# Order sums of the attention numerator moved from GpSimd adds to accumulating DMAs, with the Vector engine's step rescheduled around them

A Trainium2 kernel in raw Bass, reviewed for correctness before it was run.

## The reference

~~~python
import numpy as np
import jax
import jax.numpy as jnp
def _softmax(x, axis=-1):
    return jax.nn.softmax(x, axis=axis)
def _gelu(x):
    return jax.nn.gelu(x, approximate=True)
def _silu(x):
    return jax.nn.silu(x)
def _sigmoid(x):
    return jax.nn.sigmoid(x)
def _layernorm(x, axis=-1, eps=1e-05):
    m = jnp.mean(x, axis=axis, keepdims=True)
    v = jnp.var(x, axis=axis, keepdims=True)
    return (x - m) / jnp.sqrt(v + eps)
def _scatter_add(tgt, idx, src, axis=0):
    return tgt.at[idx].add(src)
def _segment_sum(src, seg, n):
    return jax.ops.segment_sum(src, seg, n)
kernel_name = 'mk_adaln_d1_jaxref_r4_c38039'
def setup_inputs(seed: int=0):
    np.random.seed(seed)
    _w = jnp.asarray
    def _L0_attn_setup():
        import jax, jax.numpy as jnp
        import numpy as np
        D_MODEL = 256
        N_HEADS = 16
        ORDER = 6
        P2 = 2 * ORDER - 1
        EPS_CLAMP = 1e-06
        EPS_DEN = 1e-07
        def _beta_np():
            j = np.arange(ORDER, dtype=np.float32)
            alpha = (j + 1.0) ** (-1.5)
            tail = np.flip(np.cumsum(np.flip(alpha)))
            beta = np.concatenate([np.zeros(1, np.float32), tail[1:].astype(np.float32), np.zeros(ORDER - 1, np.float32)])
            return beta / beta.sum()
        def _cheb(x):
            T = [jnp.ones_like(x), x]
            for _ in range(2, P2):
                T.append(2.0 * x * T[-1] - T[-2])
            return jnp.stack(T, axis=3)
        key = jax.random.key(seed)
        k1, k2, k3 = jax.random.split(key, 3)
        B, S, D = (2, 256, D_MODEL)
        x = jax.random.normal(k1, (B, S, D), dtype=jnp.float32)
        W_in = jax.random.normal(k2, (3 * D, D), dtype=jnp.float32) * 0.02
        W_out = jax.random.normal(k3, (D, D), dtype=jnp.float32) * 0.02
        return {'x': x, 'W_in': W_in, 'W_out': W_out}
    _L0_attn_in = _L0_attn_setup()
    def _L0_ffn_setup():
        import jax, jax.numpy as jnp
        import numpy as np
        E = 8
        K = 2
        key = jax.random.key(seed)
        ks = jax.random.split(key, 8)
        B, T, d = (4, 512, 256)
        h = 4 * d // E
        s = 0.02
        X = jax.random.normal(ks[0], (B, T, d), jnp.float32)
        routing_W = jax.random.normal(ks[1], (E, d), jnp.float32) * s
        expert_bias = jnp.zeros((E,), jnp.float32)
        sW1 = jax.random.normal(ks[2], (d, h), jnp.float32) * s
        sb1 = jnp.zeros((h,), jnp.float32)
        sW2 = jax.random.normal(ks[3], (h, d), jnp.float32) * s
        sb2 = jnp.zeros((d,), jnp.float32)
        rW1 = jax.random.normal(ks[4], (E, d, h), jnp.float32) * s
        rb1 = jnp.zeros((E, h), jnp.float32)
        rW2 = jax.random.normal(ks[5], (E, h, d), jnp.float32) * s
        rb2 = jnp.zeros((E, d), jnp.float32)
        return dict(X=X, routing_W=routing_W, expert_bias=expert_bias, sW1=sW1, sb1=sb1, sW2=sW2, sb2=sb2, rW1=rW1, rb1=rb1, rW2=rW2, rb2=rb2)
    _L0_ffn_in = _L0_ffn_setup()
    _L0_c = _w((lambda *s: np.random.randn(*s).astype(np.float32) * 0.05)(8, 256))
    _L0_wmod = _w((lambda *s: np.random.randn(*s).astype(np.float32) * 0.05)(256, 6 * 256) * 256 ** (-0.5))
    _d = {'L0_attn_x': _L0_attn_in['x'], 'L0_attn_W_in': _L0_attn_in['W_in'], 'L0_attn_W_out': _L0_attn_in['W_out'], 'L0_ffn_routing_W': _L0_ffn_in['routing_W'], 'L0_ffn_expert_bias': _L0_ffn_in['expert_bias'], 'L0_ffn_sW1': _L0_ffn_in['sW1'], 'L0_ffn_sb1': _L0_ffn_in['sb1'], 'L0_ffn_sW2': _L0_ffn_in['sW2'], 'L0_ffn_sb2': _L0_ffn_in['sb2'], 'L0_ffn_rW1': _L0_ffn_in['rW1'], 'L0_ffn_rb1': _L0_ffn_in['rb1'], 'L0_ffn_rW2': _L0_ffn_in['rW2'], 'L0_ffn_rb2': _L0_ffn_in['rb2'], 'L0_c': _L0_c, 'L0_wmod': _L0_wmod}
    _x0 = _d['L0_attn_x']
    _d['L0_attn_x'] = jax.random.normal(jax.random.fold_in(jax.random.key(seed), 1), (8, 1024, 256), dtype=_x0.dtype)
    del _x0
    return _d
def reference(L0_attn_x, L0_attn_W_in, L0_attn_W_out, L0_ffn_routing_W, L0_ffn_expert_bias, L0_ffn_sW1, L0_ffn_sb1, L0_ffn_sW2, L0_ffn_sb2, L0_ffn_rW1, L0_ffn_rb1, L0_ffn_rW2, L0_ffn_rb2, L0_c, L0_wmod):
    def _L0_attn_ref(x, W_in, W_out):
        import jax, jax.numpy as jnp
        import numpy as np
        D_MODEL = 256
        N_HEADS = 16
        ORDER = 6
        P2 = 2 * ORDER - 1
        EPS_CLAMP = 1e-06
        EPS_DEN = 1e-07
        def _beta_np():
            j = np.arange(ORDER, dtype=np.float32)
            alpha = (j + 1.0) ** (-1.5)
            tail = np.flip(np.cumsum(np.flip(alpha)))
            beta = np.concatenate([np.zeros(1, np.float32), tail[1:].astype(np.float32), np.zeros(ORDER - 1, np.float32)])
            return beta / beta.sum()
        def _cheb(x):
            T = [jnp.ones_like(x), x]
            for _ in range(2, P2):
                T.append(2.0 * x * T[-1] - T[-2])
            return jnp.stack(T, axis=3)
        B, S, D = x.shape
        H, Dh = (N_HEADS, D // N_HEADS)
        qkv = jnp.einsum('bsd,ed->bse', x, W_in)
        q, k, v = jnp.split(qkv, 3, axis=-1)
        q = q.reshape(B, S, H, Dh).transpose(0, 2, 1, 3)
        k = k.reshape(B, S, H, Dh).transpose(0, 2, 1, 3)
        v = v.reshape(B, S, H, Dh).transpose(0, 2, 1, 3)
        inv_sqrt_d = 1.0 / jnp.sqrt(jnp.float32(Dh))
        xq = jnp.clip(q * inv_sqrt_d, -1.0 + EPS_CLAMP, 1.0 - EPS_CLAMP)
        xk = jnp.clip(k * inv_sqrt_d, -1.0 + EPS_CLAMP, 1.0 - EPS_CLAMP)
        Tq = _cheb(xq)
        Tk = _cheb(xk)
        beta = jnp.asarray(_beta_np())
        Tv = Tk * v[:, :, :, None, :]
        kv_prefix = jnp.cumsum(Tv, axis=2)
        ks_prefix = jnp.cumsum(Tk.sum(axis=-1), axis=2)
        kv_beta = kv_prefix * beta[None, None, None, :, None]
        k_beta = ks_prefix * beta[None, None, None, :]
        num = (Tq * kv_beta).sum(axis=3)
        den = (Tq.sum(axis=-1) * k_beta).sum(axis=3)
        out_h = num / (den[..., None] + EPS_DEN)
        out = out_h.transpose(0, 2, 1, 3).reshape(B, S, H * Dh)
        return jnp.einsum('bsd,ed->bse', out, W_out)
    def _L0_ffn_ref(X, routing_W, expert_bias, sW1, sb1, sW2, sb2, rW1, rb1, rW2, rb2):
        import jax, jax.numpy as jnp
        import numpy as np
        E = 8
        K = 2
        B, T, d = X.shape
        shared = jax.nn.silu(X @ sW1 + sb1) @ sW2 + sb2
        logits = jnp.einsum('btd,ed->bte', X, routing_W) + expert_bias
        activation = jnp.sqrt(jax.nn.softplus(logits))
        top_vals, top_idx = jax.lax.top_k(activation, K)
        combine = jnp.sum(jax.nn.one_hot(top_idx, E, dtype=X.dtype) * top_vals[..., None], axis=-2)
        Xf = X.reshape(-1, d)
        cf = combine.reshape(-1, E)
        hdn = jax.nn.silu(jnp.einsum('nd,edh->enh', Xf, rW1) + rb1[:, None, :])
        y = jnp.einsum('enh,ehd->end', hdn, rW2) + rb2[:, None, :]
        routed = jnp.einsum('ne,end->nd', cf, y).reshape(B, T, d)
        return shared + routed
    x = L0_attn_x
    mod = (_silu(L0_c) @ L0_wmod).reshape(L0_c.shape[0], 6, 1, -1)
    sa, ca, ga, sb, cb, gb = (mod[:, 0], mod[:, 1], mod[:, 2], mod[:, 3], mod[:, 4], mod[:, 5])
    ga = (2 * (ga >= 0) - 1) * jnp.maximum(jnp.abs(ga), 0.25)
    gb = (2 * (gb >= 0) - 1) * jnp.maximum(jnp.abs(gb), 0.25)
    h = _layernorm(x, axis=-1) * (1 + ca) + sa
    x = x + ga * _L0_attn_ref(h, L0_attn_W_in, L0_attn_W_out)
    h = _layernorm(x, axis=-1) * (1 + cb) + sb
    x = x + gb * _L0_ffn_ref(h, L0_ffn_routing_W, L0_ffn_expert_bias, L0_ffn_sW1, L0_ffn_sb1, L0_ffn_sW2, L0_ffn_sb2, L0_ffn_rW1, L0_ffn_rb1, L0_ffn_rW2, L0_ffn_rb2)
    return x
_drawn_inputs = setup_inputs
def setup_inputs(seed=0):
    import zlib
    import numpy as np
    out = dict(_drawn_inputs(seed))
    spreads = {'L0_ffn_expert_bias': (0.0, 0.37),
     'L0_ffn_sb1': (0.0, 0.8),
     'L0_ffn_sb2': (0.0, 0.3),
     'L0_ffn_rb1': (0.0, 0.8),
     'L0_ffn_rb2': (0.0, 0.293)}
    factors = {'L0_attn_W_in': 8.0,
     'L0_attn_W_out': 8.0,
     'L0_ffn_sW1': 6.123,
     'L0_ffn_sW2': 5.803,
     'L0_ffn_rW1': 4.422,
     'L0_ffn_rW2': 4.147}
    for name, (base, spread) in spreads.items():
        noise = np.random.default_rng([zlib.crc32(name.encode()), seed]).standard_normal(out[name].shape)
        drawn = base * np.exp(spread * noise) if base else spread * noise
        out[name] = jnp.asarray(drawn.astype(out[name].dtype))
    for name, factor in factors.items():
        out[name] = (out[name] * factor).astype(out[name].dtype)
    return out
~~~

## The kernel before

This version passed the check below.

Parts that the change does not touch are left out, as marked.

~~~python
import concourse.bass as bass
from concourse import mybir
from contextlib import ExitStack
import math
import numpy as np
B, S, D = 8, 1024, 256
P = 128
KD = D // P
H, DH = 16, 16
E = 8
NE = E + 1
K = 2
HID = 4 * D // E
CT = 512
NT = CT // P
CB = S // CT
NC = B * CB
ORDER = 6
ND = ORDER - 1
CLIP = 1.0 - 1e-6
HPH = H // KD
QS = 32
SPL = 2 * (3 * E + 1)
LQ = 2 * QS
XS = 4
# ... lines 26 to 32 left out
GAMMA = chebyshev_weights()
# ... lines 34 to 39 left out
ROWS = head_rows()
CONSTS = {"ident": P, "headsum": 4 * QS, "densum": QS, "headsel": NT * KD * P, "kshift": 1, "rowmask": 2,
# ... lines 42 to 67 left out
def build(nc, x_d, w_in_d, w_out_d, rout_d, ebias_d, sw1_d, sb1_d, sw2_d, sb2_d,
          rw1_d, rb1_d, rw2_d, rb2_d, c_d, wmod_d, const_d, out_d):
    f32, f32r, bf16 = mybir.dt.float32, mybir.dt.float32r, mybir.dt.bfloat16
    ALU = mybir.AluOpType
    ACT = mybir.ActivationFunctionType
    AX = mybir.AxisListType
    EPS_LN, EPS_DEN = 1e-5, 1e-7
    ctx = ExitStack()
    with ctx:
        def sb(name, shape, dt=f32):
            return ctx.enter_context(nc.sbuf_tensor(name, shape, dt))
        def sem(name):
            return ctx.enter_context(nc.semaphore(name))
# ... lines 81 to 88 left out
        PC = ("-half", "half", "one", "eps", "1/D", "e")
# ... lines 90 to 104 left out
        gate_rows = nc.dram_tensor("gate_rows", [B, 2 * D], f32).ap()
# ... lines 106 to 118 left out
        NF = 18
# ... lines 120 to 139 left out
        NG = 3
# ... lines 141 to 174 left out
        tr = [ctx.enter_context(nc.psum_tensor(f"tr{k}", [P, CT], f32)) for k in range(2)]
        ring = [ctx.enter_context(nc.psum_tensor(f"ring{k}", [P, CT], f32)) for k in range(2)]
        cfb = ctx.enter_context(nc.psum_tensor("cfb", [P, CT], f32))
        misc = ctx.enter_context(nc.psum_tensor("misc", [P, CT], f32))
        acc = [ctx.enter_context(nc.psum_tensor(f"acc{k}", [P, 2, D], f32)) for k in range(2)]
        x_loaded = [sem(f"x_loaded{p}") for p in range(CB)]
        x1_stored = [sem(f"x1_stored{p}") for p in range(CB)]
        stored = [sem(f"stored{p}") for p in range(CB)]
        stats_ready = [sem(f"stats{n}_ready") for n in range(2)]
        mv_steps = [sem(f"mean_var{n}_steps") for n in range(2)]
        rstd_ready = [sem(f"rstd{n}_ready") for n in range(2)]
        norm_ready = [sem(f"normalised{n}") for n in range(2)]
        transposed = [sem(f"transposed{n}") for n in range(2)]
        high_ready = [sem(f"high{n}_ready") for n in range(2)]
        low_ready = [sem(f"low{n}_ready") for n in range(2)]
        ring_filled, ring_copied = sem("ring_filled"), sem("ring_copied")
        clipped = sem("clipped")
        squares = sem("squares")
        even_scaled = sem("q_even_scaled")
        odd_ready = sem("odd_ready")
        weighted = sem("values_weighted")
        weighted5 = sem("values_weighted_order_5")
        scanned = sem("prefix_sums")
        carried, kcarried = sem("carried"), sem("head_sums_carried")
        products = sem("order_products")
        added = sem("orders_added")
        numerator = sem("numerator")
        summed = sem("head_sums")
        ksum_ready, prod_ready = sem("key_prefix_sums"), sem("denominator_products")
        den_ready, den_eps, den_inv = sem("denominators"), sem("denominators_eps"), sem("denominators_inverse")
        inv_spread = sem("inverse_spread")
        attn_ready = sem("attention_ready")
        projected = sem("projected")
        wo_ready = sem("w_out_gated")
        x1_ready = sem("x1_ready")
        logits_ready, logT_ready, log_tok = sem("logits"), sem("logits_copied"), sem("logits_by_token")
        log_parts = sem("logit_parts")
        exp_ready, soft_steps = sem("exp_ready"), sem("softplus_steps")
        score_ready, cf_steps = sem("scores"), sem("combine_weight_steps")
        split_steps = sem("split_steps")
        split_T, cf_ready = sem("combine_transposed"), sem("combine_rows")
        cfb_ready, hidw_ready = sem("combine_spread"), sem("hidden_weighted")
        hidH_ready, hidL_ready = sem("hidden_high"), sem("hidden_low")
        expert_done = sem("expert_done")
        ffn_gated = sem("ffn_gated")
        NLOG, NSOFT, NCF, NSPLIT, NMV = 7, 13, 3, 7, 11
# ... lines 221 to 225 left out
        ALL = dict(norm=True, qkv=True, attn=True, second=True, ffn=True)
        def some(*names):
            return {k: k in names for k in ALL}
        FIRST = [(0, 0, some("norm", "qkv", "attn")), (0, 1, some("norm", "qkv", "attn", "second"))]
        LAST = [(B - 1, 0, some("qkv", "attn", "second", "ffn")), (B - 1, 1, some("attn", "second", "ffn")),
                (B, 0, some("second", "ffn")), (B, 1, some("ffn"))]
        RING = ["e0", "e1", "e2", "k0", "k1", "q0", "q1", "e3", "e4", "e5", "v0", "v1", "e6", "e7", "e8"]
        USES = len(RING)
        SPLIT = range(0, E, 2)
# ... lines 235 to 238 left out
        def ring_of(i, p, st):
            names = [u for u in RING if st["ffn" if u[0] == "e" else "qkv"]]
            if st["ffn"]:
                n = USES * CB * i + USES * p - 12
                if isinstance(i, int) and i == B:
                    n = USES * (B * CB - 1) - 12 + NE * (p + 1)
                bank = n % 2 if isinstance(i, int) else p % 2
            else:
                n, bank = 6 * (1 + number(i, p)), 0
            return {u: (n + k, (bank + k) % 2) for k, u in enumerate(names)}
        HALVES = ["k0", "k1", "q0", "q1", "v0", "v1"]
        CHUNK0 = {u: (k, k % 2) for k, u in enumerate(HALVES)}
        def ge(eng, s, value):
            if not isinstance(value, int) or value > 0:
                eng.wait_ge(s, value)
# ... lines 254 to 257 left out
        def col(t, i):
            return t[:, i:i + 1] if isinstance(i, int) else t[:, bass.ds(i, 1)]
        def gate(which):
            return gates[:, which:which + 1].to_broadcast([P, 2, D])
        def f(n):
            return feat[:, n]
        def k_(what, n):
            at = PC.index(what)
            return pool_c[:, at:at + 1].to_broadcast([P, n])
        def inv_std(pool, n, i, p):
            c = number(i, p)
            pool.wait_ge(stats_ready[n], c + 1)
            ge(pool, norm_ready[n], c)
            m0, m1, s0, s1 = (stats[:, n, :, k] for k in (1, 4, 2, 5))
            t = lambda k: ms[:, n, k]
            nc.gpsimd.tensor_tensor(t(0), m0, m1, ALU.add).then_inc(mv_steps[n], 1)
            nc.gpsimd.tensor_tensor(t(1), m0, m1, ALU.subtract).then_inc(mv_steps[n], 1)
            nc.gpsimd.tensor_tensor(t(2), s0, s1, ALU.add).then_inc(mv_steps[n], 1)
            pool.wait_ge(mv_steps[n], NMV * c + 3)
            nc.gpsimd.tensor_tensor(t(3), t(0), k_("half", NT), ALU.mult).then_inc(mv_steps[n], 1)
            nc.gpsimd.tensor_tensor(t(4), t(1), k_("half", NT), ALU.mult).then_inc(mv_steps[n], 1)
            nc.gpsimd.tensor_tensor(t(5), t(2), k_("1/D", NT), ALU.mult).then_inc(mv_steps[n], 1)
            pool.wait_ge(mv_steps[n], NMV * c + 6)
            nc.gpsimd.tensor_tensor(t(6), t(4), t(4), ALU.mult).then_inc(mv_steps[n], 1)
            nc.gpsimd.tensor_tensor(t(7), t(5), k_("eps", NT), ALU.add).then_inc(mv_steps[n], 1)
            pool.wait_ge(mv_steps[n], NMV * c + 8)
            nc.gpsimd.tensor_tensor(t(8), t(6), t(7), ALU.add).then_inc(mv_steps[n], 1)
            pool.wait_ge(mv_steps[n], NMV * c + 9)
            nc.gpsimd.tensor_tensor(t(9), t(8), k_("-half", NT), ALU.pow) \
                .then_inc(mv_steps[n], 1)
            nc.gpsimd.tensor_tensor(t(10), t(0), k_("-half", NT), ALU.mult).then_inc(mv_steps[n], 1)
            pool.wait_ge(mv_steps[n], NMV * c + 11)
            nc.gpsimd.tensor_tensor(t(11), t(10), t(9), ALU.mult).then_inc(rstd_ready[n], 1)
        def token_stats(dve, n, i, p):
# ... lines 292 to 327 left out
        with nc.Block() as block:
# ... lines 329 to 346 left out
            @block.gpsimd
            def _(pool):
                for n, what in enumerate(PC):
                    value = {"-half": -0.5, "half": 0.5, "one": 1.0, "eps": EPS_LN, "1/D": 1.0 / D, "e": math.e}[what]
# ... lines 351 to 355 left out
                nc.gpsimd.memset(blog[:, :], 0.0).then_inc(s_pow, 1)
                pool.wait_ge(s_pow, len(PC) + 5)
                for p in range(CB):
                    inv_std(pool, 0, 0, p)
# ... lines 360 to 398 left out
            def _(dve):
# ... lines 400 to 424 left out
                nc.vector.scalar_tensor_tensor(out=gfull[0:B], in0=gsign[0:B], scalar=-1.0, in1=gabs[0:B],
                                               op0=ALU.add, op1=ALU.mult).then_inc(s_g2, 1)
                dve.wait_ge(s_hi, 3)
                nc.vector.tensor_tensor(w2L[:, :, :], w2f, w2H[:, :, :].bitcast(f32), ALU.subtract)
# ... lines 429 to 479 left out
        def _(sp):
# ... lines 481 to 486 left out
            def step(i, p, gb, loads):
                if p == 0:
                    if loads or i < B:
                        ge(sp, wo_ready, i)
                        load_gate(i, 0)
                    if gb:
                        ge(sp, ffn_gated, 2 * number(i - 1, 0))
                        load_gate(i - 1, 1)
                if loads or i < B:
# ... lines 496 to 501 left out
                step(0, p, False, True)
            for p in range(CB):
                step(1, p, True, True)
            with sp.Fori(2, B - 2) as i:
                for p in range(CB):
                    step(i, p, True, True)
            for i in (B - 2, B - 1, B):
                for p in range(CB):
                    step(i, p, True, False)
            for p in range(CB):
                sp.wait_ge(x1_stored[p], 16 * B)
                sp.wait_ge(stored[p], 16 * B)
        @block.gpsimd
        def _(pool):
            g = nc.gpsimd
            def weigh_order_5(i, p):
                c = number(i, p)
                pool.wait_ge(odd_ready, 4 * c + 2)
                ge(pool, numerator, 2 * c)
                g.tensor_tensor(f(W + 4), f(KT5), f(V0), ALU.mult).then_inc(weighted5, 1)
            def add_orders(i, p, n):
                pool.wait_ge(products, ND * number(i, p) + 2 * n + 2)
                g.tensor_tensor(f(W + 2 * n), f(W + 2 * n), f(W + 2 * n + 1), ALU.add).then_inc(added, 1)
            def exps(i, p):
                c = number(i, p)
                pool.wait_ge(log_parts, NLOG * c + 4)
                ge(pool, soft_steps, NSOFT * c)
                g.tensor_tensor(best[:, U].rearrange("p t k -> p (t k)"), k_("e", NT * K),
                                best[:, NEG].rearrange("p t k -> p (t k)"), ALU.pow).then_inc(exp_ready, 1)
            def scores(i, p):
                c = number(i, p)
                pool.wait_ge(soft_steps, NSOFT * c + NSOFT)
                ge(pool, cf_steps, NCF * c)
                b = best[:, AC].rearrange("p t k -> p (t k)")
                g.tensor_tensor(b, best[:, PL].rearrange("p t k -> p (t k)"), k_("half", NT * K),
                                ALU.pow).then_inc(score_ready, 1)
            def split_weights(i, p):
                c = number(i, p)
                n = [0]
                def then(ins):
                    n[0] += 1
                    ins.then_inc(split_steps, 1)
                    pool.wait_ge(split_steps, NSPLIT * c + n[0])
                pool.wait_ge(cf_steps, NCF * c + NCF)
                ge(pool, split_T, c)
                cf = route[:, CF]
                def copy(out, in_):
# ... lines 549 to 559 left out
            def add_to_output(i, p):
                pool.wait_ge(x1_stored[p], 16 * (i + 1))
                pool.wait_ge(ffn_gated, 2 * number(i, p) + 2)
                g.dma_start(o_v[i, p], fin[:, :, :], accum_op=ALU.add).then_inc(stored[p], 16)
            def scale_wo(i):
                pool.wait_ge(gate_loaded[0], 16 * (i + 1))
                ge(pool, projected, 2 * number(i, 0))
                ga = gates[:, 0:1].to_broadcast([P, KD, D])
                g.tensor_tensor(wo_g[:, :, :], wo[:, :, :], ga, ALU.mult).then_inc(wo_ready, 1)
            def step(i, p, st):
                if st["second"]:
                    inv_std(pool, 1, *later(i, p, -1))
                if st["attn"]:
                    weigh_order_5(i, p)
                    if p == 0:
                        scale_wo(i)
                    add_orders(i, p, 0)
                if st["norm"]:
                    inv_std(pool, 0, *later(i, p, 2))
                if st["second"]:
                    exps(*later(i, p, -1))
                    scores(*later(i, p, -1))
                if st["attn"]:
                    add_orders(i, p, 1)
                if st["second"]:
                    split_weights(*later(i, p, -1))
                if st["ffn"]:
                    add_to_output(*later(i, p, -2))
            for i, p, st in FIRST:
                step(i, p, st)
            with pool.Fori(1, B - 1) as i:
                for p in range(CB):
                    step(i, p, ALL)
            for i, p, st in LAST:
                step(i, p, st)
        @block.scalar
        def _(act):
            a = nc.scalar
            def highs(n, i, p):
                c = number(i, p)
                for k in range(KD):
                    act.wait_ge(transposed[n], 2 * c + k + 1)
                    out = n1H[:, k] if n == 0 else n2H[:, p, k]
                    a.activation(out, tr[k][:, :], ACT.Copy,
                                 scale=col(mods[:, 2 * n + 1, k], i)).then_inc(high_ready[n], 1)
            def copy_qkv(i, p, use, half):
                at, bank = use[half]
                m = HALVES.index(half)
                act.wait_ge(ring_filled, at + 1)
                if m >= 4:
                    ge(act, weighted, (ND - 1) * number(i, p))
                    ge(act, weighted5, number(i, p))
                a.activation(feat[:, (K0 + p, Q0 + p, V0)[m // 2], m % 2], ring[bank][:, :], ACT.Identity,
                             bias=col(bqkv[:, (2, 3, 0, 1, 4, 5)[m]], i)).then_inc(ring_copied, 1)
            def square(i, p, q, which):
                c = number(i, p)
                x, s, qa, qb = ((K0 + p, KS, KA, KT5), (Q0 + p, QSQ, QA, QT5))[q]
                if which == 0:
                    act.wait_ge(clipped, 2 * c + q + 1)
                    if q == 0:
                        ge(act, summed, 2 * c)
                        ge(act, products, ND * c)
                    a.activation(f(s), f(x), ACT.Square).then_inc(squares, 1)
                else:
                    act.wait_ge(squares, 6 * c + 3 * q + 1)
                    a.activation(f((qa, qb)[which - 1]), f(s), ACT.Square,
# ... lines 626 to 632 left out
            def row_biases(i, use):
                if use:
                    act.wait_ge(ring_copied, use["e8"][0] + 1)
                a.activation(b1row[:, :], b1[:, i] if isinstance(i, int) else b1[:, bass.ds(i, 1)].rearrange("p a e -> p (a e)"),
                             ACT.Copy).then_inc(b1_row, 1)
            def hidden(i, p, use, e):
# ... lines 639 to 644 left out
            def hidden_high(i, p, use, e):
                if e == 0:
                    act.wait_ge(ring_copied, use["e0"][0] + 1)
                else:
                    act.wait_ge(hidw_ready, E * number(i, p) + e)
                a.activation(hidH[:, :], hid[:, e % NG], ACT.Copy).then_inc(hidH_ready, 1)
# ... lines 651 to 660 left out
            def step(i, p, st):
# ... lines 662 to 681 left out
                for half in HALVES[:4]:
                    copy(half)
                if second:
                    normalise_second(act, *prev)
                silu(3)
                high(2)
                if second:
                    highs(1, *prev)
                silu(4)
                if second:
                    copy_logits(*prev)
                if st["norm"]:
                    normalise_first(act, *later(i, p, 2))
# ... lines 695 to 706 left out
                if p == 1 and (not isinstance(i, int) or i < B):
                    row_biases(i, use if ffn else None)
                if second:
                    combine_rows(*prev)
            highs(0, 0, 0)
            normalise_first(act, 0, 1)
# ... lines 713 to 727 left out
        def _(dve):
            v = nc.vector
            def lows(n, i, p):
                c = number(i, p)
                for k in range(KD):
                    dve.wait_ge(high_ready[n], 2 * c + k + 1)
                    hi = n1H[:, k] if n == 0 else n2H[:, p, k]
                    out = n1L[:, k] if n == 0 else n2L[:, p, k]
                    v.scalar_tensor_tensor(out=out, in0=tr[k][:, :], scalar=col(mods[:, 2 * n + 1, k], i),
                                           in1=hi.bitcast(f32), op0=ALU.mult, op1=ALU.subtract).then_inc(low_ready[n], 1)
            def clip(i, p, use, q):
                dve.wait_ge(ring_copied, use[("k1", "q1")[q]][0] + 1)
                x = (K0, Q0)[q] + p
                v.tensor_scalar(f(x), f(x), CLIP, -CLIP, ALU.min, ALU.max).then_inc(clipped, 1)
            def odd(i, p, q):
                c = number(i, p)
                x, s, t3, t5 = ((K0 + p, KS, KT3, KT5), (Q0 + p, QSQ, QT3, QT5))[q]
                dve.wait_ge(squares, 6 * c + 3 * q + 3)
                if q == 0:
                    ge(dve, summed, 2 * c)
                v.scalar_tensor_tensor(out=f(t3), in0=f(s), scalar=-0.75, in1=f(x),
                                       op0=ALU.add, op1=ALU.mult).then_inc(odd_ready, 1)
                v.scalar_tensor_tensor(out=f(t5), in0=f(t5), scalar=-0.078125, in1=f(x),
                                       op0=ALU.add, op1=ALU.mult).then_inc(odd_ready, 1)
            ORDERS = (0, 1, 3, 2, 4)
            def weigh(i, p, j):
                c = number(i, p)
                n = ORDERS[j]
                val = f(V0)
                if j == 1:
                    ge(dve, projected, 2 * c)
                if j == 0:
                    v.tensor_tensor(f(W), f(K0 + p), val, ALU.mult).then_inc(weighted, 1)
                elif n == 1 or n == 3:
                    v.scalar_tensor_tensor(out=f(W + n), in0=f(KS if n == 1 else KA), scalar=-0.5 if n == 1 else -0.125,
                                           in1=val, op0=ALU.add, op1=ALU.mult).then_inc(weighted, 1)
                else:
                    dve.wait_ge(odd_ready, 4 * c + 1)
                    v.tensor_tensor(f(W + n), f(KT3), val, ALU.mult).then_inc(weighted, 1)
            def prefix(i, p, j):
                c = number(i, p)
                n = ORDERS[j]
                if n < 4:
                    dve.wait_ge(weighted, (ND - 1) * c + j + 1)
                else:
                    dve.wait_ge(weighted5, c + 1)
                if p:
                    dve.wait_ge(carried, ND * i + j + 1)
                for h in range(KD):
                    last = v.tensor_tensor_scan(feat[:, W + n, h], zero[:, 0:1].to_broadcast([P, CT]), feat[:, W + n, h],
                                                carry[:, n, h:h + 1] if p else 0.0, ALU.add, ALU.add)
                last.then_inc(scanned, 1)
                if p == 0:
                    dve.wait_ge(scanned, ND * c + j + 1)
                    v.tensor_copy(carry[:, n], feat[:, W + n, :, CT - 1]).then_inc(carried, 1)
            def order_product(i, p, j):
                c = number(i, p)
                n = ORDERS[j]
                w = f(W + n)
                dve.wait_ge(scanned, ND * c + j + 1)
                if p == 0:
                    dve.wait_ge(carried, ND * i + j + 1)
                if n in (1, 3):
                    dve.wait_ge(even_scaled, 2 * c + (n + 1) // 2)
                    v.tensor_tensor(w, w, f(QSQ if n == 1 else QA), ALU.mult).then_inc(products, 1)
                else:
                    if n:
                        dve.wait_ge(odd_ready, 4 * c + 2 + n // 2)
                    v.scalar_tensor_tensor(out=w, in0=w, scalar=GAMMA[n], in1=f((Q0 + p, 0, QT3, 0, QT5)[n]),
                                           op0=ALU.mult, op1=ALU.mult).then_inc(products, 1)
            def den_key_sums(i, p):
                c = number(i, p)
                dve.wait_ge(summed, 2 * c + 1)
                ge(dve, log_parts, NLOG * c)
                if p:
                    dve.wait_ge(kcarried, i + 1)
                v.tensor_tensor_scan(prod[:, :], cv["kshift"].to_broadcast([P, CT]), tr[0][:, :],
                                     kcarry[:, :] if p else 0.0, ALU.add, ALU.add).then_inc(ksum_ready, 1)
            def den_products(i, p):
                c = number(i, p)
                dve.wait_ge(summed, 2 * c + 2)
                dve.wait_ge(ksum_ready, c + 1)
                if p == 0:
                    v.tensor_copy(kcarry[:, :], prod[:, CT - 1:CT]).then_inc(kcarried, 1)
                    dve.wait_ge(kcarried, i + 1)
                v.tensor_tensor(prod[:, :], tr[1][:, :], prod[:, :], ALU.mult).then_inc(prod_ready, 1)
            def invert(i, p):
                c = number(i, p)
                dve.wait_ge(den_ready, c + 1)
                v.tensor_scalar(denom[:, 0], misc[:, 0:P], EPS_DEN, None, ALU.add).then_inc(den_eps, 1)
                dve.wait_ge(den_eps, c + 1)
                v.reciprocal(denom[:, 1], denom[:, 0]).then_inc(den_inv, 1)
            def finish_numerator(i, p):
                c = number(i, p)
                dve.wait_ge(products, ND * c + ND)
                dve.wait_ge(added, 2 * c + 1)
                v.tensor_tensor(f(W), f(W), f(W + 4), ALU.add).then_inc(numerator, 1)
                dve.wait_ge(numerator, 2 * c + 1)
                dve.wait_ge(added, 2 * c + 2)
                v.tensor_tensor(f(W), f(W), f(W + 2), ALU.add).then_inc(numerator, 1)
            def divide(i, p):
                c = number(i, p)
                dve.wait_ge(numerator, 2 * c + 2)
                for k in range(KD):
                    dve.wait_ge(inv_spread, 2 * c + k + 1)
                    v.tensor_tensor(attn[:, k], feat[:, W, k], tr[k][:, :], ALU.mult).then_inc(attn_ready, 1)
            def residual(i, p):
                c = number(i, p)
                ge(dve, x1_stored[p], 16 * i)
                for h in range(2):
                    dve.wait_ge(projected, 2 * c + h + 1)
                    v.tensor_tensor(x1[:, p, 2 * h:2 * h + 2], tr[h][:, :].rearrange("p (t d) -> p t d", t=2),
                                    xin_of(i, p)[:, 2 * h:2 * h + 2], ALU.add).then_inc(x1_ready, 1)
            def logit_parts(i, p):
                c = number(i, p)
                at = NLOG * c
                dve.wait_ge(log_tok, c + 1)
                ge(dve, cf_steps, NCF * c)
                terms = misc.rearrange("p (t q e) -> p t e q", t=NT, q=P // QS)[:, :, 0:E, 0:LQ // QS]
                lg = route[:, L_]
                v.tensor_reduce(lg, terms, AX.X, ALU.add).then_inc(log_parts, 1)
                others = lg.unsqueeze(2).to_broadcast([P, NT, E, E])
                own = lg.unsqueeze(3).to_broadcast([P, NT, E, E])
# ... lines 851 to 863 left out
                dve.wait_ge(log_parts, at + 6)
                v.tensor_reduce(route[:, RANK], pair, AX.X, ALU.add).then_inc(log_parts, 1)
            def softplus(i, p):
                c = number(i, p)
                at = NSOFT * c
                b = lambda k: best[:, k]
                dve.wait_ge(exp_ready, c + 1)
                ge(dve, score_ready, c)
                v.tensor_scalar(b(DN), b(U), 2.0, None, ALU.add).then_inc(soft_steps, 1)
                dve.wait_ge(soft_steps, at + 1)
                v.reciprocal(b(RC), b(DN)).then_inc(soft_steps, 1)
# ... lines 875 to 878 left out
                dve.wait_ge(soft_steps, at + 4)
                v.tensor_scalar(b(PL), b(Z2), 2.0 / 15, 2.0 / 13, ALU.mult, ALU.add).then_inc(soft_steps, 1)
                dve.wait_ge(soft_steps, at + 5)
                v.tensor_tensor(b(PL), b(PL), b(Z2), ALU.mult).then_inc(soft_steps, 1)
                for k, m in enumerate((11, 9, 7, 5, 3)):
                    dve.wait_ge(soft_steps, at + 6 + k)
                    v.scalar_tensor_tensor(out=b(PL), in0=b(PL), scalar=2.0 / m, in1=b(Z2),
                                           op0=ALU.add, op1=ALU.mult).then_inc(soft_steps, 1)
                dve.wait_ge(soft_steps, at + 11)
                v.scalar_tensor_tensor(out=b(PL), in0=b(PL), scalar=2.0, in1=b(Z),
                                       op0=ALU.add, op1=ALU.mult).then_inc(soft_steps, 1)
                dve.wait_ge(soft_steps, at + 12)
                v.tensor_tensor(b(PL), b(PL), b(MX), ALU.add).then_inc(soft_steps, 1)
            def combine_weights(i, p):
                c = number(i, p)
                dve.wait_ge(score_ready, c + 1)
                ge(dve, split_steps, NSPLIT * c)
                for k in range(K):
                    v.scalar_tensor_tensor(out=route[:, (C0, C1)[k]], in0=route[:, RANK], scalar=float(k),
                                           in1=best[:, AC, :, k:k + 1].to_broadcast([P, NT, E]),
                                           op0=ALU.is_equal, op1=ALU.mult).then_inc(cf_steps, 1)
                dve.wait_ge(cf_steps, NCF * c + 2)
                v.tensor_tensor(route[:, CF], route[:, C0], route[:, C1], ALU.add).then_inc(cf_steps, 1)
            def weigh_hidden(i, p, use, e):
                c = number(i, p)
# ... lines 904 to 909 left out
            def output(i, p):
                c = number(i, p)
                dve.wait_ge(expert_done, NE * c + NE)
                dve.wait_ge(gate_loaded[1], 16 * (i + 1))
                ge(dve, stored[1 - p], 16 * (i + p))
                for h in range(2):
                    v.tensor_tensor(fin[:, 2 * h:2 * h + 2], acc[h][:, :, :], gate(1), ALU.mult).then_inc(ffn_gated, 1)
            def step(i, p, st):
                use = ring_of(i, p, st)
                nxt, prev, exp, after2 = later(i, p, 1), later(i, p, -1), later(i, p, -2), later(i, p, 2)
                norm, qkv, attn_, second, ffn = (st[k] for k in ("norm", "qkv", "attn", "second", "ffn"))
                def expert(e):
                    if ffn:
                        weigh_hidden(*exp, use, e)
                def low(e):
                    if ffn:
                        hidden_low(*exp, e)
                if second:
                    residual(*prev)
                    token_stats(dve, 1, *prev)
                if attn_:
                    odd(i, p, 1)
                low(0)
                if qkv:
                    lows(0, *nxt)
                expert(1)
                if attn_:
                    weigh(i, p, 0)
                    weigh(i, p, 1)
                    prefix(i, p, 0)
                    weigh(i, p, 2)
                expert(2)
                if attn_:
                    prefix(i, p, 1)
                low(2)
                if second:
                    lows(1, *prev)
                if attn_:
                    order_product(i, p, 0)
                    order_product(i, p, 1)
                expert(3)
                if norm:
                    token_stats(dve, 0, *after2)
                if attn_:
                    weigh(i, p, 3)
                    prefix(i, p, 2)
                if qkv:
                    clip(*nxt, use, 0)
                    clip(*nxt, use, 1)
                if second:
                    logit_parts(*prev)
                expert(4)
                if attn_:
                    den_key_sums(i, p)
                    den_products(i, p)
                low(4)
                if second:
                    softplus(*prev)
                if attn_:
                    prefix(i, p, 3)
                expert(5)
                if attn_:
                    order_product(i, p, 2)
                    order_product(i, p, 3)
                    invert(i, p)
                expert(6)
                if second:
                    combine_weights(*prev)
                low(6)
                if attn_:
                    prefix(i, p, 4)
                expert(7)
                if attn_:
                    order_product(i, p, 4)
                expert(8)
                if attn_:
                    finish_numerator(i, p)
                    divide(i, p)
                if ffn:
                    output(*exp)
                if qkv:
                    odd(*nxt, 0)
            def low_weights():
                nc.vector.tensor_tensor(w1L[:, 0], w1f[0], w1H[:, 0].bitcast(f32), ALU.subtract).then_inc(late_weights, 1)
                nc.vector.tensor_tensor(w1L[:, 1:NE], w1f_routed, w1H[:, 1:NE].bitcast(f32),
                                        ALU.subtract).then_inc(late_weights, 1)
                dve.wait_ge(in_r2, 8 * 16)
                nc.vector.tensor_copy(r2[:, :], r2f[0:SPL, :]).then_inc(s_r2, 1)
                dve.wait_ge(s_r2, 1)
                nc.vector.tensor_tensor(r2l[0:SPL, :], r2f[0:SPL, :], r2[:, :].bitcast(f32), ALU.subtract).then_inc(s_r2, 1)
                nc.vector.tensor_scalar(r2h[0:SPL, :], r2[:, :].bitcast(f32), cv["rowmask"][0:SPL, 0:1], None,
                                        ALU.mult).then_inc(s_r2, 1)
                dve.wait_ge(s_r2, 3)
                nc.vector.scalar_tensor_tensor(out=r2[:, :], in0=r2l[0:SPL, :], scalar=cv["rowmask"][0:SPL, 1:2],
                                               in1=r2h[0:SPL, :], op0=ALU.mult, op1=ALU.add).then_inc(s_r2, 1)
                nc.vector.tensor_copy(cfsel[:, :, :], cfself[0:SPL // 2, :].rearrange("p (e m) -> p e m", e=E)).then_inc(late_weights, 1)
            def biases_out():
                dve.wait_ge(late_products, 1)
                v.tensor_tensor(b1.rearrange("p b m -> p m b"), cfb[:, 0:NE * B].rearrange("p (m b) -> p m b", m=NE),
                                b1T.unsqueeze(2).to_broadcast([P, NE, B]), ALU.add).then_inc(late_biases, 1)
                v.tensor_scalar(blog[0:E, :], cfb[0:E, 128:128 + B], eb[0:E, :], None, ALU.add).then_inc(late_biases, 1)
            lows(0, 0, 0)
            low_weights()
# ... lines 1013 to 1029 left out
        def _(pe):
            mm = nc.tensor.matmul
            def transposes(n, i, p, behind_norm=False):
                c = number(i, p)
                pe.wait_ge(norm_ready[n], c + 1)
                if behind_norm:
                    pe.wait_ge(low_ready[0], 2 * (c + 3))
                else:
                    ge(pe, x1_ready, 2 * (c - 1 if n == 0 else c + 1))
                for k in range(KD):
                    for t in range(NT):
# ... lines 1041 to 1049 left out
            def project(i, p, use, half):
# ... lines 1051 to 1053 left out
                at, bank = use[half]
                ge(pe, ring_copied, at - 1)
                w = (2, 3, 0, 1, 4, 5)[HALVES.index(half)]
                cols = slice(w * P, (w + 1) * P)
                split_product(ring[bank][:, :], [winH[:, k, cols] for k in range(KD)],
# ... lines 1059 to 1162 left out
            def step(i, p, st):
                use = ring_of(i, p, st)
                nxt, prev, exp = later(i, p, 1), later(i, p, -1), later(i, p, -2)
                qkv, attn_, second, ffn = st["qkv"], st["attn"], st["second"], st["ffn"]
                def expert(e):
                    if ffn:
                        if e + 2 < NE:
# ... lines 1170 to 1233 left out
_INS = ['L0_attn_x', 'L0_attn_W_in', 'L0_attn_W_out', 'L0_ffn_routing_W', 'L0_ffn_expert_bias', 'L0_ffn_sW1',
        'L0_ffn_sb1', 'L0_ffn_sW2', 'L0_ffn_sb2', 'L0_ffn_rW1', 'L0_ffn_rb1', 'L0_ffn_rW2', 'L0_ffn_rb2', 'L0_c',
        'L0_wmod']
def kernel(**inputs):
# ... lines 1238 to 1241 left out
    for name in _INS:
        a = np.ascontiguousarray(inputs[name])
        arrays[f"in_{name}"] = a
        args.append(nc.dram_tensor(f"in_{name}", a.shape, mybir.dt.from_np(a.dtype), kind="ExternalInput").ap())
    a = constants()
    arrays["in_constants"] = a
    args.append(nc.dram_tensor("in_constants", a.shape, mybir.dt.float32, kind="ExternalInput").ap())
    args.append(nc.dram_tensor("out", (B, S, D), mybir.dt.float32, kind="ExternalOutput").ap())
# ... lines 1250 to 1253 left out
~~~

## The change

The numerator sums five weighted order products per chunk. Two of those adds ran on GpSimd and two on the Vector engine. This version does three of them as SBUF-to-SBUF accumulating DMAs, each with its own completion semaphore, so the Vector engine keeps only the last add. The scan order becomes 0, 1, 3, 4, 2 so that the pairs for the DMAs are ready early. The Vector engine's step is rearranged so that the DMA latency hides under expert work, statistics, softplus and the denominator.

~~~diff
--- before.py
+++ after.py
@@ -196,9 +196,9 @@
         weighted5 = sem("values_weighted_order_5")
         scanned = sem("prefix_sums")
         carried, kcarried = sem("carried"), sem("head_sums_carried")
         products = sem("order_products")
-        added = sem("orders_added")
+        added = [sem(f"orders_added{n}") for n in range(3)]
         numerator = sem("numerator")
         summed = sem("head_sums")
         ksum_ready, prod_ready = sem("key_prefix_sums"), sem("denominator_products")
         den_ready, den_eps, den_inv = sem("denominators"), sem("denominators_eps"), sem("denominators_inverse")
@@ -516,13 +516,19 @@
             g = nc.gpsimd
             def weigh_order_5(i, p):
                 c = number(i, p)
                 pool.wait_ge(odd_ready, 4 * c + 2)
-                ge(pool, numerator, 2 * c)
+                ge(pool, numerator, c)
                 g.tensor_tensor(f(W + 4), f(KT5), f(V0), ALU.mult).then_inc(weighted5, 1)
             def add_orders(i, p, n):
-                pool.wait_ge(products, ND * number(i, p) + 2 * n + 2)
-                g.tensor_tensor(f(W + 2 * n), f(W + 2 * n), f(W + 2 * n + 1), ALU.add).then_inc(added, 1)
+                c = number(i, p)
+                if n < 2:
+                    pool.wait_ge(products, ND * c + 2 * n + 2)
+                else:
+                    pool.wait_ge(added[0], 16 * c + 16)
+                    pool.wait_ge(added[1], 16 * c + 16)
+                into, of = ((W, W + 1), (W + 4, W + 3), (W, W + 4))[n]
+                g.dma_start(f(into), f(of), accum_op=ALU.add).then_inc(added[n], 16)
             def exps(i, p):
                 c = number(i, p)
                 pool.wait_ge(log_parts, NLOG * c + 4)
                 ge(pool, soft_steps, NSOFT * c)
@@ -575,13 +581,15 @@
                         scale_wo(i)
                     add_orders(i, p, 0)
                 if st["norm"]:
                     inv_std(pool, 0, *later(i, p, 2))
+                if st["attn"]:
+                    add_orders(i, p, 1)
                 if st["second"]:
                     exps(*later(i, p, -1))
                     scores(*later(i, p, -1))
                 if st["attn"]:
-                    add_orders(i, p, 1)
+                    add_orders(i, p, 2)
                 if st["second"]:
                     split_weights(*later(i, p, -1))
                 if st["ffn"]:
                     add_to_output(*later(i, p, -2))
@@ -748,12 +756,13 @@
                 v.scalar_tensor_tensor(out=f(t3), in0=f(s), scalar=-0.75, in1=f(x),
                                        op0=ALU.add, op1=ALU.mult).then_inc(odd_ready, 1)
                 v.scalar_tensor_tensor(out=f(t5), in0=f(t5), scalar=-0.078125, in1=f(x),
                                        op0=ALU.add, op1=ALU.mult).then_inc(odd_ready, 1)
-            ORDERS = (0, 1, 3, 2, 4)
+            ORDERS = (0, 1, 3, 4, 2)
+            BY_WEIGHT = (0, 1, 3, 2)
             def weigh(i, p, j):
                 c = number(i, p)
-                n = ORDERS[j]
+                n = BY_WEIGHT[j]
                 val = f(V0)
                 if j == 1:
                     ge(dve, projected, 2 * c)
                 if j == 0:
@@ -767,9 +776,9 @@
             def prefix(i, p, j):
                 c = number(i, p)
                 n = ORDERS[j]
                 if n < 4:
-                    dve.wait_ge(weighted, (ND - 1) * c + j + 1)
+                    dve.wait_ge(weighted, (ND - 1) * c + BY_WEIGHT.index(n) + 1)
                 else:
                     dve.wait_ge(weighted5, c + 1)
                 if p:
                     dve.wait_ge(carried, ND * i + j + 1)
@@ -819,16 +828,13 @@
                 v.reciprocal(denom[:, 1], denom[:, 0]).then_inc(den_inv, 1)
             def finish_numerator(i, p):
                 c = number(i, p)
                 dve.wait_ge(products, ND * c + ND)
-                dve.wait_ge(added, 2 * c + 1)
-                v.tensor_tensor(f(W), f(W), f(W + 4), ALU.add).then_inc(numerator, 1)
-                dve.wait_ge(numerator, 2 * c + 1)
-                dve.wait_ge(added, 2 * c + 2)
+                dve.wait_ge(added[2], 16 * c + 16)
                 v.tensor_tensor(f(W), f(W), f(W + 2), ALU.add).then_inc(numerator, 1)
             def divide(i, p):
                 c = number(i, p)
-                dve.wait_ge(numerator, 2 * c + 2)
+                dve.wait_ge(numerator, c + 1)
                 for k in range(KD):
                     dve.wait_ge(inv_spread, 2 * c + k + 1)
                     v.tensor_tensor(attn[:, k], feat[:, W, k], tr[k][:, :], ALU.mult).then_inc(attn_ready, 1)
             def residual(i, p):
@@ -947,44 +953,45 @@
                 if attn_:
                     order_product(i, p, 0)
                     order_product(i, p, 1)
                 expert(3)
+                if attn_:
+                    prefix(i, p, 2)
+                    order_product(i, p, 2)
+                    prefix(i, p, 3)
+                expert(4)
+                if attn_:
+                    order_product(i, p, 3)
+                low(4)
+                if second:
+                    logit_parts(*prev)
                 if norm:
                     token_stats(dve, 0, *after2)
                 if attn_:
+                    den_key_sums(i, p)
+                    den_products(i, p)
                     weigh(i, p, 3)
-                    prefix(i, p, 2)
+                if second:
+                    softplus(*prev)
+                expert(5)
+                if attn_:
+                    prefix(i, p, 4)
                 if qkv:
                     clip(*nxt, use, 0)
                     clip(*nxt, use, 1)
-                if second:
-                    logit_parts(*prev)
-                expert(4)
-                if attn_:
-                    den_key_sums(i, p)
-                    den_products(i, p)
-                low(4)
-                if second:
-                    softplus(*prev)
-                if attn_:
-                    prefix(i, p, 3)
-                expert(5)
-                if attn_:
-                    order_product(i, p, 2)
-                    order_product(i, p, 3)
+                expert(6)
+                if attn_:
                     invert(i, p)
-                expert(6)
+                low(6)
+                if attn_:
+                    order_product(i, p, 4)
+                expert(7)
                 if second:
                     combine_weights(*prev)
-                low(6)
-                if attn_:
-                    prefix(i, p, 4)
-                expert(7)
-                if attn_:
-                    order_product(i, p, 4)
+                if attn_:
+                    finish_numerator(i, p)
                 expert(8)
                 if attn_:
-                    finish_numerator(i, p)
                     divide(i, p)
                 if ffn:
                     output(*exp)
                 if qkv:
~~~

## The check

The check is the build for the chip, then a run in the instruction-level simulator with its race detector on. The run must end, and the outputs must be finite and agree with the reference within bounds. The ways it can end:

A. it passes
B. a data race: two accesses to the same memory (SBUF, PSUM or DRAM) that nothing orders, a PSUM bank conflict among them
C. a semaphore race: a wait that different increments can meet, or an increment or clear that is not ordered with a wait and can change what the wait sees
D. deadlock or hang: instructions wait on each other for ever, whether the build finds the cycle, the simulator stops, or the run times out
E. NaN or inf turns up in an output or on the way
F. wrong values: finite, but they differ from the reference by more than the check allows
G. a read of memory that was never written or still holds another tile's data, or an access out of bounds
H. the build refuses the kernel: no space, an operand or instruction that the hardware rules do not allow, or a check of the builder such as low-precision accumulation
I. the chip stops the program with an error

## The review, before the run

**Accumulating DMAs (new path).**
- Issue from GpSimd is right: the Trainium skill's DMA page allows accumulation only on the software path, and `add_to_output` already uses it.
- `added[0]` does W += W+1 after `products` reaches 5c+2, so orders 0 and 1 are done.
- `added[1]` does W+4 += W+3 after 5c+4. With the new `ORDERS`, those four products are orders 0, 1, 3 and 4. Safe.
- `added[2]` does W += W+4 after both earlier DMAs report `16 * c + 16`. The skill's DMA page warns that an accumulate reads its destination and writes it later, so this wait is needed and is present.
- Each semaphore has one DMA in flight. The next `added[0]` or `added[1]` follows GpSimd's own wait. The next `added[2]` follows products that the Vector engine makes after `finish_numerator` waited on the last one. The largest value is 256.

**Reuse of W..W+4.**
- `weigh_order_5` rewrites W+4 after `ge(pool, numerator, c)`. `numerator` now rises once per chunk, after `added[2]` has read W+4. Safe.
- W+1 and W+3 are rewritten by the Vector engine only after it waited on `added[2]`, which covers the other two. `divide` waits for `numerator` c+1. Safe.

**Counts after the reorder.**
- `weighted` keeps its order through `BY_WEIGHT`; `prefix` asks for index+1, so order 2 asks for 4c+4. Safe.
- `carried` and `scanned` go by j. `odd_ready` and `even_scaled` go by n. Both are consistent.
- `den_key_sums` still follows `logit_parts`.
- `clip` runs later, but ACT's first square of the next chunk already waits for all 5 products of the current chunk. `clip` still precedes the last product. No new cycle there.

**Queue order across engines: the least trusted place.** ACT and PE order are unchanged, while the Vector engine's order moved a lot. `token_stats(dve, 0, *after2)` used to sit between `expert(3)` and `expert(4)`. It now comes after `low(4)` and `logit_parts(*prev)`.

The relevant ACT order is `silu(4)`, `copy_logits`, `normalise_first(act, *later(i, p, 2))`, then lines left out. `hidden_high` for expert 4 waits on `hidw_ready` at 8c+4, which needs `silu(4)` first. No `high(4)` appears between `silu(4)` and `normalise_first`, so it must lie in the omitted lines after `normalise_first`.

Trace of step (1, 0), the first with both `norm` and `ffn` set; exp is (0, 0) and after2 is (2, 0), chunk 4:
- The Vector engine finishes `expert(4)` and `order_product(i, p, 3)`, then stops in `low(4)`. `hidden_low` needs the high half of expert 4. Its body is not shown, but the low half is the hidden value minus `hidH`, so it must wait on `hidH_ready`.
- ACT stops in `normalise_first` for chunk 4, before `high(4)`. It needs `rstd_ready[0]` at 5 and only chunks 0 to 3 have been supplied.
- GpSimd has issued `add_orders(i, p, 0)` and stops in `inv_std(pool, 0, ...)` on `pool.wait_ge(stats_ready[n], c + 1)`, that is 5.
- The increment to 5 comes from `token_stats(dve, 0, *after2)`, queued behind `low(4)` on the Vector engine.

The cycle is Vector, ACT, GpSimd, Vector, and no in-order queue can step past its wait. The old order called `token_stats` before `expert(4)`, so the cycle was absent. Steps (0, 0) and (0, 1) escape because `low` does nothing without `ffn`.

A second tight place is `weigh(i, p, 3)`, now behind `den_products`. ACT's copy of v0 and v1 waits for it, so PE must issue the head sums before it needs those ring banks back. That PE code is not shown.

**Numerics and space.** The sums are the same in fp32 with another association. There are two extra semaphores and no new buffer.

Chances: A 6%, B 4%, C 1%, D 84%, E 1%, F 1%, G 1%, H 2%, I 0%.

Forecast: D.

## The result

The version deadlocked.

~~~text
DeadlockException: Deadlock detected!
simulate(): machine quiescent with 41 timeline(s) still parked — deadlock:
  core 0 I-2183: parked on SemWait { wait: SyncWait { sync_type: semaphore, id: 160, ant_name: Some("hidden_high"), wait_mode: sem_ge_imm, wait_value: Some(3), wait_reg: None }, receive_overhead_ns: 7 }
  core 0 I-2185: parked on DeviceAcquire { device: Engine { engine: DVE, component: WAIT_STAGE }, role: OTHER, parts: DeviceParts { mask: 65535, mode: 0 } }
  core 0 I-319: parked on SemWait { wait: SyncWait { sync_type: semaphore, id: 146, ant_name: Some("x1_ready"), wait_mode: sem_ge_imm, wait_value: Some(6), wait_reg: None }, receive_overhead_ns: 0 }
  core 0 I-4348: parked on DeviceAcquire { device: Engine { engine: PE, component: WAIT_STAGE }, role: OTHER, parts: DeviceParts { mask: 65535, mode: 0 } }
  core 0 I-4348: parked on SemWait { wait: SyncWait { sync_type: semaphore, id: 121, ant_name: Some("ring_copied"), wait_mode: sem_ge_imm, wait_value: Some(28), wait_reg: None }, receive_overhead_ns: 29 }
  core 0 I-4349: parked on DeviceAcquire { device: Engine { engine: PE, component: WAIT_STAGE }, role: OTHER, parts: DeviceParts { mask: 65535, mode: 0 } }
  core 0 I-4350: parked on DeviceAcquire { device: Engine { engine: PE, component: WAIT_STAGE }, role: OTHER, parts: DeviceParts { mask: 65535, mode: 0 } }
  core 0 I-4351: parked on DeviceAcquire { device: Engine { engine: PE, component: WAIT_STAGE }, role: OTHER, parts: DeviceParts { mask: 65535, mode: 0 } }
  core 0 I-4352: parked on DeviceAcquire { device: Engine { engine: PE, component: WAIT_STAGE }, role: OTHER, parts: DeviceParts { mask: 65535, mode: 0 } }
  core 0 I-4353: parked on DeviceAcquire { device: Engine { engine: PE, component: WAIT_STAGE }, role: OTHER, parts: DeviceParts { mask: 65535, mode: 0 } }
  core 0 I-4355: parked on DeviceAcquire { device: Engine { engine: PE, component: WAIT_STAGE }, role: OTHER, parts: DeviceParts { mask: 65535, mode: 0 } }
  core 0 I-4356: parked on DeviceAcquire { device: Engine { engine: PE, component: WAIT_STAGE }, role: OTHER, parts: DeviceParts { mask: 65535, mode: 0 } }
  core 0 I-4364: parked on DeviceAcquire { device: Engine { engine: PE, component: WAIT_STAGE }
~~~

## The repair

A later version passed the same check. Against the failing version:

~~~diff
--- before.py
+++ after.py
@@ -192,18 +192,19 @@
         squares = sem("squares")
         even_scaled = sem("q_even_scaled")
         odd_ready = sem("odd_ready")
         weighted = sem("values_weighted")
         weighted5 = sem("values_weighted_order_5")
         scanned = sem("prefix_sums")
         carried, kcarried = sem("carried"), sem("head_sums_carried")
         products = sem("order_products")
         added = [sem(f"orders_added{n}") for n in range(3)]
+        sum_begun = sem("order_sums_begun")
         numerator = sem("numerator")
         summed = sem("head_sums")
         ksum_ready, prod_ready = sem("key_prefix_sums"), sem("denominator_products")
         den_ready, den_eps, den_inv = sem("denominators"), sem("denominators_eps"), sem("denominators_inverse")
         inv_spread = sem("inverse_spread")
         attn_ready = sem("attention_ready")
         projected = sem("projected")
         wo_ready = sem("w_out_gated")
         x1_ready = sem("x1_ready")
@@ -521,18 +522,19 @@
                 g.tensor_tensor(f(W + 4), f(KT5), f(V0), ALU.mult).then_inc(weighted5, 1)
             def add_orders(i, p, n):
                 c = number(i, p)
                 if n < 2:
                     pool.wait_ge(products, ND * c + 2 * n + 2)
                 else:
                     pool.wait_ge(added[0], 16 * c + 16)
                     pool.wait_ge(added[1], 16 * c + 16)
                 into, of = ((W, W + 1), (W + 4, W + 3), (W, W + 4))[n]
+                pool.sem_inc(sum_begun, 1)
                 g.dma_start(f(into), f(of), accum_op=ALU.add).then_inc(added[n], 16)
             def exps(i, p):
                 c = number(i, p)
                 pool.wait_ge(log_parts, NLOG * c + 4)
                 ge(pool, soft_steps, NSOFT * c)
                 g.tensor_tensor(best[:, U].rearrange("p t k -> p (t k)"), k_("e", NT * K),
                                 best[:, NEG].rearrange("p t k -> p (t k)"), ALU.pow).then_inc(exp_ready, 1)
             def scores(i, p):
                 c = number(i, p)
@@ -950,28 +952,29 @@
                 low(2)
                 if second:
                     lows(1, *prev)
                 if attn_:
                     order_product(i, p, 0)
                     order_product(i, p, 1)
                 expert(3)
                 if attn_:
                     prefix(i, p, 2)
+                if norm:
+                    token_stats(dve, 0, *after2)
+                if attn_:
                     order_product(i, p, 2)
                     prefix(i, p, 3)
                 expert(4)
                 if attn_:
                     order_product(i, p, 3)
                 low(4)
                 if second:
                     logit_parts(*prev)
-                if norm:
-                    token_stats(dve, 0, *after2)
                 if attn_:
                     den_key_sums(i, p)
                     den_products(i, p)
                     weigh(i, p, 3)
                 if second:
                     softplus(*prev)
                 expert(5)
                 if attn_:
                     prefix(i, p, 4)
~~~

## Which parts matter

Each of these was run through the same check:

- only the part of the repair at lines 201 to 201 (from `numerator = sem("numerator")`) of the failing version: deadlocked, as before
- only the part of the repair at lines 959 to 959 (from `order_product(i, p, 2)`) of the failing version: failed with a data race ("RaceCondition: Single-core race (core 0) / WRITE(stats) without proper synchronization with prior op READ(stats) which is Pool instruction #45, but this WRITE is only synchronized with Pool instructions through #41. / Prior Instruction I-444 :  PL TensorTensor out=[dt.float32@ms_set+4:[[96, 128], [1, 4]]] in=[dt.float32@stats_set+1:[[48, 128], [6, 4]], dt.float32@stats_set+4:[[48, 128], [6, 4]]] op=AluOpType.subtract  update:S[mean_var0_steps]++1")
- only the part of the repair at lines 967 to 968 (from `if norm:`) of the failing version: deadlocked, as before
- the repair without its part at lines 530 to 530 (from `g.dma_start(f(into), f(of), accum_op=ALU.add).then_inc(added[n], 16)`) of the failing version: passed the check
- the repair without its part at lines 959 to 959 (from `order_product(i, p, 2)`) of the failing version: deadlocked, as before
- the repair without its part at lines 967 to 968 (from `if norm:`) of the failing version: failed with a data race ("RaceCondition: Single-core race (core 0) / WRITE(stats) without proper synchronization with prior op READ(stats) which is Pool instruction #45, but this WRITE is only synchronized with Pool instructions through #41. / Prior Instruction I-445 :  PL TensorTensor out=[dt.float32@ms_set+4:[[96, 128], [1, 4]]] in=[dt.float32@stats_set+1:[[48, 128], [6, 4]], dt.float32@stats_set+4:[[48, 128], [6, 4]]] op=AluOpType.subtract  update:S[mean_var0_steps]++1")

## Why

**Fault.** Of the calls that the change moved on the Vector engine, the one at fault is `token_stats(dve, 0, *after2)`. It stood between `expert(3)` and `expert(4)`. In the failing version it stands after `low(4)` and `logit_parts(*prev)`.

**Code order in step (1, 0).** Here exp is (0, 0), and after2 is taken as (2, 0), chunk 4, since `later` is in omitted lines.
- Vector: `expert(4)`, `order_product(i, p, 3)`, `low(4)`, `logit_parts`, then `token_stats` for chunk 4.
- GpSimd: `add_orders(i, p, 0)`, then `inv_std(pool, 0, ...)`, which begins with `pool.wait_ge(stats_ready[n], c + 1)`, that is 5.
- ACT: `silu(4)`, `copy_logits(*prev)`, `normalise_first` for chunk 4. `high(4)` and `silu(5)` can only be in the omitted lines after it.

**Who waits for whom.** Vector at `low(4)` waits for the high half of expert 4. ACT makes that only after `normalise_first`, which needs `rstd_ready[0]` for chunk 4. GpSimd supplies that from `inv_std`, which waits for `stats_ready[0]` to reach 5. The signal for 5 comes from `token_stats`, behind `low(4)` on Vector. The cycle closes.

**The message, counted out.**
- `SPLIT` is 0, 2, 4, 6, so `hidden_high` rises four times per chunk. A wait for 3 is the third high half of chunk 0, expert 4. The instruction parked on the DVE wait stage, I-2185, follows closely after this wait.
- In step (1, 0), `ring_of` gives n = 30 + 0 - 12 = 18, so e4 is 26, e5 is 27, v0 is 28 and v1 is 29. PE's `ring_copied` wait for 28 is v1's `at - 1` and needs e5 copied. ACT has therefore not finished `silu(5)`.
- `x1_ready` at 6 needs the residual of chunk 2, which belongs to step (1, 1). It is a later consequence. Which engine holds that wait is not shown.

**Repair.** Two hunks are one move: `token_stats` is inserted before `order_product(i, p, 2)` (line 959) and removed from its late place (lines 967 to 968). It then runs ahead of `low(4)`, so GpSimd and ACT can proceed. This removes the cycle and does not merely silence the check.

The runs confirm that both halves are needed:
- Insertion without removal calls `token_stats` twice per step. The second call overwrites `stats` while GpSimd may still be reading, and the run ends in the reported race.
- Removal without insertion leaves nothing in the step to raise `stats_ready[0]`, and the run deadlocks. Its message is not shown, so it may stop elsewhere.

**Not involved.** `pool.sem_inc(sum_begun, 1)` is not needed: the repair passes without it. The declaration of `sum_begun` alone still deadlocks. The move without that declaration was not run, but nothing printed then uses it. The accumulating DMAs, the new `ORDERS`, and the late `clip` and `weigh(i, p, 3)` are all unchanged in the passing version.

**Not settled.** The printed message is cut off before any GpSimd or identifiable ACT wait. The bodies of `token_stats`, `normalise_first`, `high` and `hidden_low` are omitted, so their links are inferred. ACT stopping in `copy_logits` instead is unlikely: ACT and PE code is the same in the passing version. `token_stats` directly before `low(4)` might also do (not run).

## On a chip

It would hang on a chip too, since every wait in the cycle is a semaphore wait in the kernel's own code whose increment sits behind another of those waits. The Trainium skill's page "Debugging Trainium Hangs" lists unsatisfiable semaphore waits as a usual cause of kernel hangs, ending in an execute timeout. No chip run is shown.

## The review in hindsight

The review was right in both letter and cause. The deciding step was to note what the moved call had passed: "`token_stats(dve, 0, *after2)` used to sit between `expert(3)` and `expert(4)`. It now comes after `low(4)`". It then asked which engine feeds `low(4)` and what that engine must finish first.

Using ACT's visible order, it placed `high(4)` after `normalise_first` by elimination, although the lines were omitted. It then followed `rstd_ready[0]` to GpSimd and `stats_ready[0]` back to the Vector engine. It also picked the right trip, step (1, 0), because `low` does nothing without `ffn`. The tool's `hidden_high` wait for 3 fits that place.

The second tight place, `weigh(i, p, 3)` behind `den_products`, was left open. The passing version keeps that order, so it was harmless. The DMA and count checks marked safe are also consistent with the repair, which leaves those lines alone.

## What to carry to other kernels

When a call that raises a semaphore moves later in one engine's in-order program, list every wait it now stands behind. For each, follow the signal through the other engines and see whether it needs what the moved call supplies. Trace the first trip in which every part is switched on, because earlier trips may skip the wait that closes the cycle. A move is two edits: here the insertion alone ended in a data race and the removal alone still in a deadlock.
